# A change to a kernel

A Trainium2 kernel in raw Bass. Each change is traced through the code before it is run; then its result is given, and at the end why.

## The inputs

From the reference program:

~~~python
kernel_name = 'mk_gnn_resnorm_d2_gnn_r8_3e3e88'
~~~

The reference program's inputs, by name, type and shape:

~~~text
x: float32 [6250, 256]
src: int32 [200000]
dst: int32 [200000]
edge_attr_64: float32 [200000, 64]
edge_weight: float32 [200000]
L0_gnn_W_edge: float32 [64, 64]
L0_gnn_W_n2m: float32 [128, 256]
L0_gnn_Wq: float32 [128, 128]
L0_gnn_bq: float32 [128]
L0_gnn_Wk: float32 [128, 128]
L0_gnn_bk: float32 [128]
L0_gnn_Wv: float32 [128, 128]
L0_gnn_bv: float32 [128]
L0_gnn_We: float32 [128, 64]
L0_gnn_Wskip: float32 [128, 128]
L0_gnn_bskip: float32 [128]
L0_gnn_Wbeta: float32 [1, 384]
L0_gnn_W_m2n: float32 [256, 128]
L1_gnn_wq: float32 [256, 256]
L1_gnn_bq: float32 [256]
L1_gnn_wk: float32 [256, 256]
L1_gnn_bk: float32 [256]
L1_gnn_wv: float32 [256, 256]
L1_gnn_bv: float32 [256]
L1_gnn_ws: float32 [256, 256]
L1_gnn_bs: float32 [256]
L1_gnn_we: float32 [1, 1]
L1_gnn_be: float32 [1]
L1_gnn_g1: float32 [256]
L1_gnn_b1: float32 [256]
L1_gnn_g2: float32 [256]
L1_gnn_b2: float32 [256]
L1_gnn_w_ff1: float32 [256, 512]
L1_gnn_b_ff1: float32 [512]
L1_gnn_w_ff2: float32 [512, 256]
L1_gnn_b_ff2: float32 [256]
~~~

## The kernel

This version passes the check below. Parts that the changes do not touch are left out, as marked.

~~~python
from contextlib import ExitStack
import numpy as np
import concourse.bass as bass
from concourse import mybir
F32, BF16, I32 = mybir.dt.float32, mybir.dt.bfloat16, mybir.dt.int32
ALU = mybir.AluOpType
ACT = mybir.ActivationFunctionType
AX = mybir.AxisListType
P = 128
N, E, D = 6250, 200000, 256
DM, DR, HEADS = 128, 64, 4
OUTC = DM // HEADS
NW = 52
NP = NW * P
JT = 4
# ... lines 16 to 22 left out
NPAIR = NC * CH
# ... lines 24 to 27 left out
U = 4
EPS = 1e-5
def after(eng, sem, value):
    if not (isinstance(value, int) and value <= 0):
        eng.wait_ge(sem, value)
def stand_by(eng, gate, sem, value):
    if isinstance(value, int):
        after(eng, sem, value)
    else:
        eng.wait_ge(sem, value)
        eng.sem_inc(gate, 1)
def build(nc, a, out):
    ctx = ExitStack()
    with ctx:
        def sb(name, shape, dt=F32):
            return ctx.enter_context(nc.sbuf_tensor(name, shape, dt))
        def sem(name):
            return ctx.enter_context(nc.semaphore(name))
# ... lines 46 to 49 left out
        xr_d = dram("xr_d", (NW, P, DM))
        acc0_d = dram("acc0_d", (NW + NPAIR, P, DM + HEADS))
        x1_d = dram("x1_d", (NP, D))
        q1_d = dram("q1_d", (NW, P, 3 * (D + 1)), BF16)
        acc1_d = dram("acc1_d", (NW + NPAIR, P, D + 1))
        ident = sb("ident", [P, P])
# ... lines 56 to 62 left out
        minus_half = sb("minus_half", [P, 1])
# ... lines 64 to 70 left out
        w_beta = sb("w_beta", [P, 3, DM])
        w_m2n = sb("w_m2n", [P, D])
        w_q1 = sb("w_q1", [P, 2, D])
        b_q1 = sb("b_q1", [P, 2])
        w_k1t = sb("w_k1t", [P, 2, D + 1])
        w_v1 = sb("w_v1", [P, 2, D])
        w_s1 = sb("w_s1", [P, 2, D])
        w_f1 = sb("w_f1", [P, 2, 2 * D])
        b_f1 = sb("b_f1", [P, 4])
        w_f2 = sb("w_f2", [P, 4, D])
        rows1 = sb("vecs1", [P, 7, D])
        we_be = sb("we_be", [P, 2])
        BV, BS, G1, B1, G2, B2, BF2 = range(7)
# ... lines 84 to 99 left out
        ps = ctx.enter_context(nc.psum_tensor("ps", [P, 8, 512], F32))
# ... lines 101 to 152 left out
        nrow, nh, nh2 = slot_buffers(D), slot_buffers(D), slot_buffers(D)
        nT, nT2 = slot_buffers(4, P), slot_buffers(4, P)
        nbig, nxr = slot_buffers(4 * DM), slot_buffers(DM)
        nacc, nsum, nres = slot_buffers(D + 1), slot_buffers(D + 1), slot_buffers(D + 1)
        nden, nz, nst, nmv = slot_buffers(HEADS), slot_buffers(8), slot_buffers(6), slot_buffers(2)
        nve, nrs = slot_buffers(1), slot_buffers(1)
        nq = [sb(f"nq{b}", [P, 3, D + 1], BF16) for b in range(U)]
        s_w = sem("weights_loaded")
        s_sched = sem("sched_loaded")
        s_iota = sem("iotas_ready")
        s_zero = sem("zero_rows_ready")
        s_zst = sem("zeros_stored")
        s_cst = sem("constants_ready")
        s_win = sem("windows_ready")
        s_start = sem("starts_ready")
        s_stp = sem("starts_copied")
        s_begun = sem("begun_ready")
        s_pairs = sem("pairs_ready")
        s_tab = sem("tables_ready")
        s_wcp, s_wc = sem("edge_weight_product"), sem("edge_weight_ready")
        s_phase = sem("phase_done")
        phases = [0]
        def end_phase(eng, n):
            eng.drain().then_inc(s_phase, 1)
            eng.wait_ge(s_phase, 5 * n)
        def window(ap, w):
            return ap[bass.ds(w, 1)].rearrange("o p c -> (o p) c")
        def node_rows(ap, w):
            return ap[bass.ds(w * P, P), :]
        def slots(name):
            return [sem(f"{name}{b}") for b in range(U)]
        n0 = dict(load=slots("n0_loaded"), store=slots("n0_stored"), m=sem("n0_m"), mT=sem("n0_mT"),
# ... lines 185 to 196 stand in the diff
                     "acc", "go", "first")
            s = {x: sem(f"l{n}_{x}") for x in names}
            for x in ("ld_row", "ld_q", "ld_ea", "gathered", "stored"):
                s[x] = [sem(f"l{n}_{x}{b}") for b in range(2)]
            return s
        s_l = [edge_sems(0), edge_sems(1)]
        s_idx = [sem(f"ld_idx{st}") for st in range(CH)]
# ... lines 204 to 206 left out
        L0, L1 = Layer(), Layer()
        L0.s, L0.H, L0.D, L0.table, L0.q_d, L0.acc_d, L0.AW = s_l[0], HEADS, DM, kv_d, q0_d, acc0_d, DM + HEADS
        L1.s, L1.H, L1.D, L1.table, L1.q_d, L1.acc_d, L1.AW = s_l[1], 1, D, x1_d, q1_d, acc1_d, D + 1
        L0.QD, L1.QD = DM, D + 1
        L0.idx_before, L1.idx_before = 0, 16 * NC
        for L in (L0, L1):
            L.R = NI * L.H
        def chunks(eng, emit):
# ... lines 215 to 217 left out
            with eng.Fori(2, NC // 2) as k:
                emit(2 * k, 0, True, True)
                emit(2 * k + 1, 1, True, True)
            if NC % 2:
                emit(NC - 1, 0, True, True)
            emit(NC, NC % 2, False, True)
        def windows(eng, emit):
# ... lines 225 to 230 stand in the diff
            return ps[:, 2 * b:2 * b + 2, :].rearrange("p k n -> p (k n)")
        def e_ps(b):
            return ps[:, 2 * b + 1, :]
        def agg_ps(L, b):
            return ps[:, 4 + b, 0:L.AW]
        turn_ps = ps[:, 6, :]
        arr_ps, back_ps, so_ps = ps[:, 7, 0:P], ps[:, 7, P:P + 2 * NI], ps[:, 6, 3 * P:3 * P + HEADS]
        qb_ps = [ps[:, 7, 208 + 3 * NI * b:208 + 3 * NI * (b + 1)] for b in range(2)]
        @block.sync
        def _(sp):
            gate = sem("sp_gate")
            def wait(s, value):
                stand_by(sp, gate, s, value)
            sp.dma_start(sched[:, :, :], a["sched"]).then_inc(s_sched, 16)
# ... lines 245 to 254 left out
            for dst, src in loads:
                sp.dma_start(dst, src).then_inc(s_w, 16)
            assert len(loads) == N_WEIGHTS
            def node0(k):
                for b in range(U):
                    w = k * U + b
                    wait(n0["m"], w - U + 1)
                    sp.dma_start(nx[b][:, :, :], a["xT"][:, :, bass.ds(w * P, P)]).then_inc(n0["load"][b], 16)
                for b in range(U):
                    w = k * U + b
                    wait(n0["res"], w + 1)
                    sp.dma_start(node_rows(kv_d, w), nres[b][:, 0:2 * DM]).then_inc(n0["store"][b], 16)
                    sp.dma_start(window(q0_d, w), nq[b][:, :, 0:DM]).then_inc(n0["store"][b], 16)
                    sp.dma_start(window(xr_d, w), nxr[b][:, :]).then_inc(n0["store"][b], 16)
            windows(sp, node0)
            for b in range(U):
                sp.wait_ge(n0["store"][b], 48 * (NW // U))
            for n in range(2):
                sp.wait_ge(s_zst, 16 * 2 * NW)
            sp.wait_ge(s_tab, 1)
            end_phase(sp, 1)
            def edge_loads(L):
                s = L.s
                def load_idx(c, par):
                    wait(s["masked"], c - 1)
                    wait(s["go"], CH * (c - 1))
                    wait(s["gathered"][0], 64 * (CH // 2) * (c - 1))
                    wait(s["gathered"][1], 64 * (CH // 2) * (c - 1))
# ... lines 283 to 286 left out
                def load_rows(c, par, st):
# ... lines 288 to 290 left out
                    wait(s["oht"], g - 1)
                    if st == 2:
                        wait(s["first"], c + 1)
                    sp.dma_start(dst_row[b][:, :], a["dst_row"][bass.ds(t, 1), :].partition_broadcast(P))\
                      .then_inc(s["ld_row"][b], 16)
                    wait(s["q"], g - 1)
                    sp.dma_start(qw[b][:, :, 0:L.QD], window(L.q_d, w).rearrange("p (k n) -> p k n", k=3))\
                      .then_inc(s["ld_q"][b], 16)
                    if L is L0:
                        wait(s["e"], g - 1)
                        sp.dma_start(ea[b][0:DR, :], a["eaT"][:, bass.ds(t * SUPER, SUPER)])\
                          .then_inc(s["ld_ea"][b], 16)
                    else:
                        if st == 0:
                            wait(s["masked"], c - 1)
                        wait(s["ld_ea"][b], 16 * (CH // 2 * c + st // 2))
# ... lines 307 to 309 left out
                def emit(c, par, scores, sums):
                    if not scores:
                        return
                    if not sums:
                        load_idx(0, 0)
                    for st in range(CH):
                        load_rows(c, par, st)
                        if st == 2 and not (isinstance(c, int) and c == NC - 1):
                            load_idx(c + 1, 1 - par)
                chunks(sp, emit)
                for b in range(2):
# ... lines 321 to 358 stand in the diff
        def _(pool):
            pool.iota(iota_row[:, :], [[1, P]], base=0, channel_multiplier=0, allow_small_or_imprecise_dtypes=True)
            pool.iota(iota_col[:, :], [[0, 1]], base=0, channel_multiplier=1, allow_small_or_imprecise_dtypes=True)
            pool.iota(pair_no[:, :], [[1, NPAIR]], base=0, channel_multiplier=0, allow_small_or_imprecise_dtypes=True)
            for h in (HEADS, 1):
# ... lines 364 to 366 left out
            pool.memset(minus_half[:, :], -0.5)
# ... lines 368 to 394 left out
            for w in range(NW):
                pool.dma_start(acc0_d[w], zero_rows[:, 0:L0.AW]).then_inc(s_zst, 16)
                pool.dma_start(acc1_d[w], zero_rows[:, 0:L1.AW]).then_inc(s_zst, 16)
            end_phase(pool, 1)
            def gathers(L):
                s = L.s
                def emit(c, par, scores, sums):
                    for st in range(CH if scores else 0):
                        b, n = st % 2, CH // 2 * c + st // 2
                        pool.wait_ge(s_idx[st], L.idx_before + 16 * (c + 1))
                        after(pool, s["agg"], CH * (c - 2) + st + 1)
                        after(pool, s["gathered"][b], 64 * n)
                        pool.sem_inc(s["go"], 1)
                        for j in range(JT):
                            pool.indirect_dma_start(
                                out=rows[par][:, st, j, :], out_offset=None, in_=L.table,
# ... lines 411 to 430 stand in the diff
            def wait(s, value):
                stand_by(act, gate, s, value)
            act.wait_ge(s_wcp, 1)
            act.activation(w_c[0:DR, :], ps[0:DR, 7, 0:DM], ACT.Copy).then_inc(s_wc, 1)
            def node0(k):
                for b in range(U):
                    wait(n0["m"], U * k + b + 1)
                    wait(n0["big"], U * (k - 1) + b + 1)
                    act.activation(nT[b][:, 0, :], ps[:, 2 * b, 0:P], ACT.Copy).then_inc(n0["mT"], 1)
            windows(act, node0)
            end_phase(act, 1)
            def edge(L):
                s = L.s
                def spread_nodes(c, st):
                    g, b = CH * c + st, st % 2
                    wait(s["ld_row"][b], 16 * (CH // 2 * c + st // 2 + 1))
                    wait(s["q"], g - 1)
# ... lines 448 to 452 left out
                def edge_nodes(c, par, st):
                    b = st % 2
                    wait(s["agg"], CH * c + st - 1)
                    for j in range(JT):
                        act.activation(oh[b][:, j, :], iota_row[:, :], ACT.Abs, scale=-1.0, bias=rel[par][:, st, j:j + 1])
                def messages(c, par, st):
                    b = st % 2
                    pr = prob[par][:, st * JT:(st + 1) * JT, 0:L.H]
                    if L is L0:
                        act.activation(oh[b][:, :, :], oh[b][:, :, :], ACT.Relu, scale=-1.0, bias=ones[:, 0:1])
                        act.activation(msg[b][:, :, 0:L.AW].rearrange("p j (h c) -> p j h c", h=HEADS)[:, :, :, OUTC],
                                       pr, ACT.Copy).then_inc(s["msgp"], 1)
                    else:
                        wait(s["agg"], CH * c + st - 1)
                        for j in range(JT):
                            act.activation(msg[b][:, j, 0:D], rows[par][:, st, j, :], ACT.Copy, scale=pr[:, j, :])
                        act.activation(msg[b][:, :, D:D + 1], pr, ACT.Copy).then_inc(s["msgp"], 1)
                def store(c, st):
# ... lines 471 to 473 left out
                    act.dma_start(window(L.acc_d, w), acc[b][:, 0:L.AW]).then_inc(s["stored"][b], 16)
                def emit(c, par, scores, sums):
# ... lines 476 to 483 left out
                    if sums:
                        wait(s["turned"], past + 1)
                        act.activation(pen_r[0:L.R, 0:P], turn_ps[0:L.R, P:2 * P], ACT.Copy).then_inc(s["pens"], 1)
# ... lines 487 to 490 left out
                    if sums:
                        wait(s["shrink_in"], past + 1)
                        act.activation(shrink[0:L.H, :], shrink_in[0:L.H, :], ACT.Exp).then_inc(s["shrink"], 1)
                        wait(s["below"], past + 1)
                        wait(s["agg"], CH * (past - 1))
                        act.activation(prob[pp][:, :, 0:L.H], below[:, 0:L.R].rearrange("p (n h) -> p n h", h=L.H),
                                       ACT.Exp).then_inc(s["prob"], 1)
                        act.drain()
                    for st in range(2, CH):
# ... lines 500 to 504 left out
                        else:
# ... lines 506 to 508 left out
                            for m, r in enumerate(SUMMED[st] if sums else ()):
# ... lines 510 to 514 left out
                        for r in SUMMED[st - 1] if sums else ():
                            store(past, r)
                    if sums:
                        for r in SUMMED[CH - 1]:
                            store(past, r)
# ... lines 520 to 562 stand in the diff
            v.tensor_scalar(ident[:, :], iota_row[:, :], iota_col[:, 0:1], None, ALU.is_equal)
            v.tensor_scalar(tri[:, :], iota_row[:, :], iota_col[:, 0:1], None, ALU.is_gt)
            v.memset(ones[:, :], 1.0)
            v.drain().then_inc(s_cst, 1)
# ... lines 567 to 571 left out
            v.tensor_tensor(n_win[:, :], sched_f[:, :, 1], sched_f[:, :, 0], ALU.subtract)
            v.tensor_tensor(d_win[:, :], sched_f[:, :, 0], sched_f[:, :, 2], ALU.subtract)
# ... lines 574 to 593 left out
            v.tensor_scalar(base_tab[:, :], w_of[:, :], float(P), None, ALU.mult)
            v.tensor_scalar(node_tab[:, :], w_of[:, :], float(P), iota_col[:, 0:1], ALU.mult, ALU.add)
            v.memset(keep_tab[:, 0:1], 0.0)
            v.tensor_tensor(keep_tab[:, 1:NPAIR], w_of[:, 1:NPAIR], w_of[:, 0:NPAIR - 1], ALU.is_equal)
            v.scalar_tensor_tensor(save_of[:, :], pair_no[:, :], float(NW), w_of[:, :], ALU.add, ALU.subtract)
            v.drain()
            v.memset(save_of[:, NPAIR - 1:NPAIR], 0.0)
            v.drain()
            v.tensor_tensor(save_of[:, 0:NPAIR - 1], save_of[:, 0:NPAIR - 1], keep_tab[:, 1:NPAIR], ALU.mult)
            v.drain()
            v.tensor_tensor(save_of[:, :], save_of[:, :], w_of[:, :], ALU.add)
# ... lines 605 to 620 stand in the diff
            def node0(k):
                for b in range(U):
                    v.wait_ge(n0["big"], U * k + b + 1)
                    after(v, n0["store"][b], 48 * k)
                    proj = ps[:, 2 * b + 1, :]
                    v.tensor_tensor(nbig[b][:, 0:DM], proj[:, 0:DM], b_qkvs[:, 0:DM], ALU.add)
# ... lines 627 to 633 stand in the diff
                s, H, R = L.s, L.H, L.R
                def first_node(c, par):
                    v.wait_ge(s["ld_row"][0], 16 * (CH // 2 * c + 1))
                    v.tensor_tensor(rel_first[par][0:H, :], dst_row[0][0:H, 0:1], base_tab[0:H, bass.ds(CH * c, 1)],
                                    ALU.subtract).then_inc(s["first"], 1)
                def spread_nodes(c, st):
                    g, b, n = CH * c + st, st % 2, CH // 2 * c + st // 2
                    v.wait_ge(s["ld_row"][b], 16 * (n + 1))
                    after(v, s["q"], g - 1)
# ... lines 643 to 659 left out
                def dots(c, par, st):
# ... lines 661 to 663 left out
                    for j in range(JT):
                        i = v.tensor_tensor_reduce(
                            out=prod[:, j, :], in0=rows[par][:, st, j, :], in1=q_ps(L, b)[:, j * D:(j + 1) * D],
                            scale=1.0, scalar=0.0, op0=ALU.mult, op1=ALU.add,
                            accum_out=score[par][:, st * JT + j, 0:1])
# ... lines 669 to 742 left out
                def subtract(c, par):
# ... lines 744 to 747 left out
                    v.tensor_tensor(below[:, 0:R], biased[:, :, 0:H].rearrange("p n h -> p (n h)") if H == HEADS else
                                    biased[:, :, 0], turn_ps[:, 2 * P:2 * P + R], ALU.subtract).then_inc(s["below"], 1)
# ... lines 750 to 753 left out
                def weigh(c, par, st):
                    g, b = CH * c + st, st % 2
                    after(v, s["agg"], g - 1)
                    if L is L0:
                        v.wait_ge(s["prob"], c + 1)
                        m = msg[b][:, :, 0:L.AW].rearrange("p j (h c) -> p j h c", h=HEADS)[:, :, :, 0:OUTC]
                        v.tensor_tensor(m, rows[par][:, st, :, DM:2 * DM].rearrange("p j (h c) -> p j h c", h=HEADS),
                                        prob[par][:, st * JT:(st + 1) * JT, :].unsqueeze(3)
                                        .to_broadcast([P, JT, HEADS, OUTC]), ALU.mult).then_inc(s["msg"], 1)
# ... lines 763 to 773 left out
                def accumulate(c, st):
# ... lines 775 to 778 left out
                    v.scalar_tensor_tensor(acc[b][:, 0:L.AW], old[:, 0:L.AW], keep_tab[:, bass.ds(g, 1)], agg_ps(L, b),
                                           ALU.mult, ALU.add).then_inc(s["acc"], 1)
                def emit(c, par, scores, sums):
# ... lines 782 to 790 left out
                    for st in range(CH):
# ... lines 792 to 811 left out
                        if sums and st == 2:
                            shrink_sums(past)
                        for m, r in enumerate(SUMMED[st - 1] if sums and st else ()):
# ... lines 815 to 818 left out
                    if scores and L is L0:
                        scores_of(c, par, CH - 1)
                    if sums:
                        for r in SUMMED[CH - 1]:
                            accumulate(past, r)
                    v.drain()
# ... lines 825 to 923 stand in the diff
            def mm(out_, lhsT, rhs, first=True, last=True):
                return pe.matmul(out_, lhsT=lhsT, rhs=rhs, start=first, stop=last)
            pe.wait_ge(s_cst, 1)
            pe.wait_ge(s_win, 1)
            for gcol in range(SG):
                for m in range(gcol + 1):
                    i = mm(ps[:, 0, gcol:gcol + 1], tri[:, :] if m == gcol else ones[:, :], n_win[:, m:m + 1],
# ... lines 931 to 933 left out
            for bank, part in ((1, begun), (2, stepped)):
                for gcol in range(SG):
                    i = mm(ps[:, bank, 0:NPAIR], ones[:, :], part[:, gcol, :], gcol == 0, gcol == SG - 1)
            i.then_inc(s_pairs, 1)
            pe.wait_ge(s_w, 16 * N_WEIGHTS)
            mm(ps[0:DR, 7, 0:DM], w_edge[:, :], w_et[:, :]).then_inc(s_wcp, 1)
            pe.wait_ge(s_tab, 1)
            pe.wait_ge(s_wc, 1)
            def node0(k):
                for b in range(U):
                    pe.wait_ge(n0["load"][b], 16 * (k + 1))
# ... lines 945 to 947 left out
                    i.then_inc(n0["m"], 1)
                for b in range(U):
                    pe.wait_ge(n0["mT"], U * k + b + 1)
                    after(pe, n0["res"], U * (k - 1) + b + 1)
                    mm(ps[:, 2 * b + 1, :], nT[b][:, 0, :], w_qkvs[:, :]).then_inc(n0["big"], 1)
            windows(pe, node0)
            end_phase(pe, 1)
            def edge(L):
# ... lines 956 to 974 left out
                def turn(c):
# ... lines 976 to 979 left out
                    pe.transpose(turn_ps[0:R, P:2 * P], pn, ident[:, :]).then_inc(s["turned"], 1)
# ... lines 981 to 988 left out
                def turn_back(c):
                    stand_by(pe, gate, s["full"], c + 1)
                    pe.transpose(turn_ps[:, 2 * P:2 * P + R], full[0:R, :], ident[0:R, 0:R]).then_inc(s["fullT"], 1)
                    stand_by(pe, gate, s["so_in"], c + 1)
                    mm(so_ps[:, 0:H], first_oh[0:H, :], shrink_d[0:H, 0:H]).then_inc(s["so"], 1)
# ... lines 994 to 1001 left out
                def emit(c, par, scores, sums):
# ... lines 1003 to 1014 left out
                    if scores and L is L0:
                        front(c, par, 2)
                    if sums:
# ... lines 1018 to 1020 left out
                    for st in range(2, CH):
                        if scores and st + 1 < CH:
                            front(c, par, st + 1)
                        for r in SUMMED[st] if sums else ():
                            back(past, pp, r)
# ... lines 1026 to 1090 stand in the diff
    from concourse.bass_utils import run_bass_kernel_spmd
    def arr(v):
        return np.asarray(v)
    def halves(m):
        m = arr(m)
        return m.reshape(-1, P, m.shape[1]).transpose(1, 0, 2)
    x, src, dst = arr(x), arr(src), arr(dst)
# ... lines 1098 to 1106 left out
    before = np.full(EP, -1, dst.dtype)
# ... lines 1108 to 1142 left out
~~~

## The check

Each version is built for the chip and then run in the instruction-level simulator with its race detector on. The run must end, and the outputs must be finite and agree with the reference within bounds. A version can fail by a data race, a semaphore race, a deadlock, NaN or inf, wrong values, a read of memory that it has not written, or a refusal by the build. The simulator fills memory that was never written with NaN and refuses most reads of bytes that still belong to an earlier tile.

## Change 1, to the kernel above

~~~diff
--- before.py
+++ after.py
@@ -185,12 +185,14 @@
                   big=sem("n0_projected"), res=sem("n0_biased"))
         n1 = dict(load=slots("n1_loaded"), store=slots("n1_stored"), z=sem("n1_gate_sum"), en=sem("n1_gate_exp"),
                   mix=sem("n1_mixed"), tp=sem("n1_mixedT"), tc=sem("n1_mixedT_copied"), y=sem("n1_out"),
-                  var=sem("n1_var"), rstd=sem("n1_rstd"), x1=sem("n1_x1"), xt=sem("n1_x1T"), xc=sem("n1_x1T_copied"),
+                  x1=sem("n1_x1"), xt=sem("n1_x1T"), xc=sem("n1_x1T_copied"),
                   q=sem("n1_qT"), qc=sem("n1_qT_copied"), qk=sem("n1_qk"), split=sem("n1_split"))
         n2 = dict(load=slots("n2_loaded"), store=slots("n2_stored"), mean=sem("n2_attention"), tp=sem("n2_T"),
-                  tc=sem("n2_T_copied"), lin=sem("n2_linear"), var=sem("n2_var"), rstd=sem("n2_rstd"), x2=sem("n2_x2"),
+                  tc=sem("n2_T_copied"), lin=sem("n2_linear"), x2=sem("n2_x2"),
                   xt=sem("n2_x2T"), xc=sem("n2_x2T_copied"), u=sem("n2_up"), g=sem("n2_gelu"), f=sem("n2_ffn"),
                   res=sem("n2_result"))
+        roots1 = [(sem("n1_var"), sem("n1_rstd"))]
+        roots2 = [(sem(f"n2_var{r}"), sem(f"n2_rstd{r}")) for r in range(3)]
         def edge_sems(n):
             names = ("oht", "e", "q", "score", "masked", "turned", "pens", "ends", "arranged", "carries", "spreadback",
                      "full", "fullT", "below", "prob", "shrink_in", "shrink", "so_in", "so", "msg", "msgp", "agg",
@@ -225,6 +227,20 @@
             emit(0)
             with eng.Fori(1, NW // U) as k:
                 emit(k)
+        def pipeline(eng, *items):
+            def step(n, k, i):
+                for stage, lag in items:
+                    turn, slot = divmod(i - lag, U)
+                    if not isinstance(n, int) or 0 <= n - lag < NW:
+                        stage(n - lag, slot, k + turn)
+            lags = [lag for stage, lag in items]
+            for n in range(min(0, *lags), 2 * U):
+                step(n, 0, n)
+            with eng.Fori(2, NW // U - 1) as k:
+                for i in range(U):
+                    step(U * k + i, k, i)
+            for n in range(NW - U, NW + max(lags)):
+                step(n, 0, n)
         def q_ps(L, b):
             if L.H == HEADS:
                 return ps[:, 2 * b, :]
@@ -321,38 +337,33 @@
                     sp.wait_ge(s["stored"][b], 16 * NPAIR // 2)
             edge_loads(L0)
             end_phase(sp, 2)
-            def node1(k):
-                for b in range(U):
-                    w = k * U + b
-                    wait(n1["x1"], w - U + 1)
-                    sp.dma_start(nacc[b][:, 0:L0.AW], window(acc0_d, w)).then_inc(n1["load"][b], 16)
-                    sp.dma_start(nxr[b][:, :], window(xr_d, w)).then_inc(n1["load"][b], 16)
-                    sp.dma_start(nrow[b][:, :], node_rows(a["x"], w)).then_inc(n1["load"][b], 16)
-                for b in range(U):
-                    w = k * U + b
-                    wait(n1["x1"], w + 1)
-                    sp.dma_start(node_rows(x1_d, w), nres[b][:, 0:D]).then_inc(n1["store"][b], 16)
-                    wait(n1["split"], w + 1)
-                    sp.dma_start(window(q1_d, w).rearrange("p (k n) -> p k n", k=3), nq[b][:, :, :])\
-                      .then_inc(n1["store"][b], 16)
-            windows(sp, node1)
+            def n1_load(w, b, k):
+                wait(n1["x1"], w - U + 1)
+                sp.dma_start(nacc[b][:, 0:L0.AW], window(acc0_d, w)).then_inc(n1["load"][b], 16)
+                sp.dma_start(nxr[b][:, :], window(xr_d, w)).then_inc(n1["load"][b], 16)
+                sp.dma_start(nrow[b][:, :], node_rows(a["x"], w)).then_inc(n1["load"][b], 16)
+            def n1_store_x1(w, b, k):
+                wait(n1["x1"], w + 1)
+                sp.dma_start(node_rows(x1_d, w), nres[b][:, 0:D]).then_inc(n1["store"][b], 16)
+            def n1_store_q(w, b, k):
+                wait(n1["split"], w + 1)
+                sp.dma_start(window(q1_d, w).rearrange("p (k n) -> p k n", k=3), nq[b][:, :, :])\
+                  .then_inc(n1["store"][b], 16)
+            pipeline(sp, (n1_load, -2), (n1_store_x1, 1), (n1_store_q, 2))
             for b in range(U):
                 sp.wait_ge(n1["store"][b], 32 * (NW // U))
             end_phase(sp, 3)
             edge_loads(L1)
             end_phase(sp, 4)
-            def node2(k):
-                for b in range(U):
-                    w = k * U + b
-                    wait(n2["x2"], w - U + 1)
-                    sp.dma_start(nacc[b][:, :], window(acc1_d, w)).then_inc(n2["load"][b], 16)
-                    wait(n2["res"], w - U + 1)
-                    sp.dma_start(nrow[b][:, :], node_rows(x1_d, w)).then_inc(n2["load"][b], 16)
-                for b in range(U):
-                    w = k * U + b
-                    wait(n2["res"], w + 1)
-                    sp.dma_start(node_rows(out, w), nres[b][:, 0:D]).then_inc(n2["store"][b], 16)
-            windows(sp, node2)
+            def n2_load(w, b, k):
+                wait(n2["x2"], w - U + 1)
+                sp.dma_start(nacc[b][:, :], window(acc1_d, w)).then_inc(n2["load"][b], 16)
+                wait(n2["res"], w - U + 1)
+                sp.dma_start(nrow[b][:, :], node_rows(x1_d, w)).then_inc(n2["load"][b], 16)
+            def n2_store(w, b, k):
+                wait(n2["res"], w + 1)
+                sp.dma_start(node_rows(out, w), nres[b][:, 0:D]).then_inc(n2["store"][b], 16)
+            pipeline(sp, (n2_load, -1), (n2_store, 2))
             for b in range(U):
                 sp.wait_ge(n2["store"][b], 16 * (NW // U))
         @block.gpsimd
@@ -411,20 +422,18 @@
                                 in_offset=bass.IndirectOffsetOnAxis(ap=idx[par][:, st, j:j + 1], axis=0))\
                                 .then_inc(s["gathered"][b], 16)
                 chunks(pool, emit)
-            def root(n, k, count):
-                for b in range(U):
-                    pool.wait_ge(n["var"], count(k, b))
-                    pool.tensor_tensor(nrs[b][:, :], nve[b][:, :], minus_half[:, :], ALU.pow).then_inc(n["rstd"], 1)
+            def root(var_rstd):
+                def stage(w, b, k):
+                    pool.wait_ge(var_rstd[0], w + 1)
+                    pool.tensor_tensor(nrs[b][:, :], nve[b][:, :], minus_half[:, :], ALU.pow).then_inc(var_rstd[1], 1)
+                return stage
             gathers(L0)
             end_phase(pool, 2)
-            windows(pool, lambda k: root(n1, k, lambda k, b: U * k + b + 1))
+            pipeline(pool, (root(roots1[0]), 1))
             end_phase(pool, 3)
             gathers(L1)
             end_phase(pool, 4)
-            def roots(k):
-                for r in range(3):
-                    root(n2, k, lambda k, b: 3 * U * k + r * U + b + 1)
-            windows(pool, roots)
+            pipeline(pool, (root(roots2[0]), 1), (root(roots2[1]), 2), (root(roots2[2]), 2))
         @block.scalar
         def _(act):
             gate = sem("act_gate")
@@ -520,43 +529,41 @@
                 chunks(act, emit)
             edge(L0)
             end_phase(act, 2)
-            def node1(k):
-                for b in range(U):
-                    wait(n1["z"], U * k + b + 1)
-                    act.activation(nz[b][:, 3:4], nz[b][:, 2:3], ACT.Exp, scale=-1.0).then_inc(n1["en"], 1)
-                for b in range(U):
-                    wait(n1["tp"], U * k + b + 1)
-                    act.activation(nT[b][:, 0, :], ps[:, 2 * b, 0:P], ACT.Copy).then_inc(n1["tc"], 1)
-                for b in range(U):
-                    wait(n1["xt"], U * k + b + 1)
-                    act.activation(nT[b][:, 2:4, :], ps[:, 2 * b, 0:2 * P].rearrange("p (k n) -> p k n", k=2), ACT.Copy)\
-                       .then_inc(n1["xc"], 1)
-                for b in range(U):
-                    wait(n1["q"], U * k + b + 1)
-                    for m in range(2):
-                        i = act.activation(nT2[b][:, m, :], ps[:, 2 * b + 1, m * P:(m + 1) * P], ACT.Identity,
-                                           bias=b_q1[:, m:m + 1])
-                    i.then_inc(n1["qc"], 1)
-            windows(act, node1)
+            def n1_gate(w, b, k):
+                wait(n1["z"], w + 1)
+                act.activation(nz[b][:, 3:4], nz[b][:, 2:3], ACT.Exp, scale=-1.0).then_inc(n1["en"], 1)
+            def n1_mixedT(w, b, k):
+                wait(n1["tp"], w + 1)
+                act.activation(nT[b][:, 0, :], ps[:, 2 * b, 0:P], ACT.Copy).then_inc(n1["tc"], 1)
+            def n1_x1T(w, b, k):
+                wait(n1["xt"], w + 1)
+                act.activation(nT[b][:, 2:4, :], ps[:, 2 * b, 0:2 * P].rearrange("p (k n) -> p k n", k=2), ACT.Copy)\
+                   .then_inc(n1["xc"], 1)
+            def n1_qT(w, b, k):
+                wait(n1["q"], w + 1)
+                for m in range(2):
+                    i = act.activation(nT2[b][:, m, :], ps[:, 2 * b + 1, m * P:(m + 1) * P], ACT.Identity,
+                                       bias=b_q1[:, m:m + 1])
+                i.then_inc(n1["qc"], 1)
+            pipeline(act, (n1_gate, 0), (n1_x1T, 1), (n1_mixedT, 0), (n1_qT, 1))
             end_phase(act, 3)
             edge(L1)
             end_phase(act, 4)
-            def node2(k):
-                for b in range(U):
-                    wait(n2["tp"], U * k + b + 1)
-                    act.activation(nT[b][:, :, :], ps[:, 2 * b, :].rearrange("p (k n) -> p k n", k=4), ACT.Copy)\
-                       .then_inc(n2["tc"], 1)
-                for b in range(U):
-                    wait(n2["xt"], U * k + b + 1)
-                    act.activation(nT[b][:, 0:2, :], ps[:, 2 * b, 0:2 * P].rearrange("p (k n) -> p k n", k=2), ACT.Copy)\
-                       .then_inc(n2["xc"], 1)
-                for b in range(U):
-                    wait(n2["u"], U * k + b + 1)
-                    for m in range(4):
-                        i = act.activation(nT2[b][:, m, :], ps[:, 2 * b + 1, m * P:(m + 1) * P], ACT.Gelu_apprx_tanh,
-                                           bias=b_f1[:, m:m + 1])
-                    i.then_inc(n2["g"], 1)
-            windows(act, node2)
+            def n2_T(w, b, k):
+                wait(n2["tp"], w + 1)
+                act.activation(nT[b][:, :, :], ps[:, 2 * b, :].rearrange("p (k n) -> p k n", k=4), ACT.Copy)\
+                   .then_inc(n2["tc"], 1)
+            def n2_x2T(w, b, k):
+                wait(n2["xt"], w + 1)
+                act.activation(nT[b][:, 0:2, :], ps[:, 2 * b, 0:2 * P].rearrange("p (k n) -> p k n", k=2), ACT.Copy)\
+                   .then_inc(n2["xc"], 1)
+            def n2_gelu(w, b, k):
+                wait(n2["u"], w + 1)
+                for m in range(4):
+                    i = act.activation(nT2[b][:, m, :], ps[:, 2 * b + 1, m * P:(m + 1) * P], ACT.Gelu_apprx_tanh,
+                                       bias=b_f1[:, m:m + 1])
+                i.then_inc(n2["g"], 1)
+            pipeline(act, (n2_x2T, 1), (n2_gelu, 1), (n2_T, 0))
         @block.vector
         def _(v):
             v.wait_ge(s_iota, 1)
@@ -605,16 +612,17 @@
             v.drain()
             v.tensor_copy(tw_int[0:1, 2, :], save_of[0:1, :])
             v.drain().then_inc(s_tab, 1)
-            def each(op):
-                for b in range(U):
-                    op(b)
-                v.drain()
-            def split(n, src, scale, done):
-                each(lambda b: v.tensor_scalar(nq[b][:, 0, 0:n], src(b), scale, None, ALU.mult))
-                each(lambda b: v.scalar_tensor_tensor(nsum[b][:, 0:n], src(b), scale, nq[b][:, 0, 0:n],
-                                                      ALU.mult, ALU.subtract))
-                each(lambda b: v.tensor_copy(nq[b][:, 1, 0:n], nsum[b][:, 0:n]))
-                for b in range(U):
+            def split(slots, n, src, scale, done):
+                for b in slots:
+                    v.tensor_scalar(nq[b][:, 0, 0:n], src(b), scale, None, ALU.mult)
+                v.drain()
+                for b in slots:
+                    v.scalar_tensor_tensor(nsum[b][:, 0:n], src(b), scale, nq[b][:, 0, 0:n], ALU.mult, ALU.subtract)
+                v.drain()
+                for b in slots:
+                    v.tensor_copy(nq[b][:, 1, 0:n], nsum[b][:, 0:n])
+                v.drain()
+                for b in slots:
                     v.tensor_tensor(nq[b][:, 2, 0:n], nsum[b][:, 0:n], nq[b][:, 1, 0:n], ALU.subtract)\
                      .then_inc(done, 1)
             v.wait_ge(s_w, 16 * N_WEIGHTS)
@@ -627,7 +635,7 @@
                     v.tensor_tensor(nres[b][:, 0:2 * DM], proj[:, DM:3 * DM], b_qkvs[:, DM:3 * DM], ALU.add)
                     v.tensor_tensor(nxr[b][:, :], proj[:, 3 * DM:4 * DM], b_qkvs[:, 3 * DM:4 * DM], ALU.add)
                 v.drain()
-                split(DM, lambda b: nbig[b][:, 0:DM], OUTC ** -0.5, n0["res"])
+                split(range(U), DM, lambda b: nbig[b][:, 0:DM], OUTC ** -0.5, n0["res"])
             windows(v, node0)
             end_phase(v, 1)
             def edge(L):
@@ -825,99 +833,105 @@
                 chunks(v, emit)
             edge(L0)
             end_phase(v, 2)
-            def moments(n):
-                v.drain()
-                each(lambda b: v.bn_stats(nst[b][:, :], nh[b][:, :]))
-                each(lambda b: v.bn_aggr(nmv[b][:, :], nst[b][:, :]))
-                for b in range(U):
-                    v.tensor_scalar(nve[b][:, :], nmv[b][:, 1:2], EPS, None, ALU.add).then_inc(n["var"], 1)
+            def moments(b, var):
+                v.drain()
+                v.bn_stats(nst[b][:, :], nh[b][:, :])
+                v.drain()
+                v.bn_aggr(nmv[b][:, :], nst[b][:, :])
+                v.drain()
+                v.tensor_scalar(nve[b][:, :], nmv[b][:, 1:2], EPS, None, ALU.add).then_inc(var, 1)
             def normal(out_, b):
                 return v.tensor_scalar(out_, nh[b][:, :], nmv[b][:, 0:1], nrs[b][:, 0:1], ALU.subtract, ALU.mult)
-            def node1(k):
-                def heads(ap):
-                    return ap.rearrange("p (h c) -> p h c", h=HEADS)
-                def sums(b):
-                    return heads(nacc[b][:, 0:L0.AW])
-                mean = [nsum[b][:, 0:DM] for b in range(U)]
-                less = [nbig[b][:, 0:DM] for b in range(U)]
-                mixed = [nbig[b][:, DM:2 * DM] for b in range(U)]
-                for b in range(U):
-                    v.wait_ge(n1["load"][b], 48 * (k + 1))
-                each(lambda b: v.tensor_scalar(nden[b][:, :], sums(b)[:, :, OUTC], 1e-16, None, ALU.add))
-                each(lambda b: v.reciprocal(nden[b][:, :], nden[b][:, :]))
-                each(lambda b: v.tensor_tensor(heads(mean[b]), sums(b)[:, :, 0:OUTC],
-                                               nden[b][:, :].unsqueeze(2).to_broadcast([P, HEADS, OUTC]), ALU.mult))
-                each(lambda b: v.tensor_tensor(less[b], mean[b], nxr[b][:, :], ALU.subtract))
-                for m in range(3):
-                    for b in range(U):
-                        i = v.tensor_tensor_reduce(
-                            out=mixed[b], in0=(mean[b], nxr[b][:, :], less[b])[m], in1=w_beta[:, m, :], scale=1.0,
-                            scalar=nz[b][:, m - 1:m] if m else 0.0, op0=ALU.mult, op1=ALU.add,
-                            accum_out=nz[b][:, m:m + 1])
-                        if m == 2:
-                            i.then_inc(n1["z"], 1)
-                    v.drain()
-                v.wait_ge(n1["en"], U * (k + 1))
-                each(lambda b: v.tensor_scalar(nz[b][:, 4:5], nz[b][:, 3:4], 1.0, None, ALU.add))
-                each(lambda b: v.reciprocal(nz[b][:, 5:6], nz[b][:, 4:5]))
-                each(lambda b: v.tensor_scalar(nz[b][:, 6:7], nz[b][:, 5:6], -1.0, None, ALU.mult))
-                for b in range(U):
-                    v.scalar_tensor_tensor(mixed[b], less[b], nz[b][:, 6:7], mean[b], ALU.mult, ALU.add)\
-                     .then_inc(n1["mix"], 1)
-                for b in range(U):
-                    v.wait_ge(n1["y"], U * k + b + 1)
-                    v.tensor_tensor(nh[b][:, :], nrow[b][:, :], ps[:, 2 * b + 1, 0:D], ALU.add)
-                moments(n1)
-                for b in range(U):
-                    v.wait_ge(n1["rstd"], U * k + b + 1)
-                    after(v, n1["store"][b], 32 * k)
-                    normal(nres[b][:, 0:D], b).then_inc(n1["x1"], 1)
-                v.wait_ge(n1["qk"], U * (k + 1))
-                split(D + 1, lambda b: ps[:, 2 * b, 0:D + 1], D ** -0.5, n1["split"])
-            windows(v, node1)
+            def heads(ap):
+                return ap.rearrange("p (h c) -> p h c", h=HEADS)
+            mean = [nsum[b][:, 0:DM] for b in range(U)]
+            less = [nbig[b][:, 0:DM] for b in range(U)]
+            mixed = [nbig[b][:, DM:2 * DM] for b in range(U)]
+            def n1_mean(w, b, k):
+                v.wait_ge(n1["load"][b], 48 * (k + 1))
+                sums = heads(nacc[b][:, 0:L0.AW])
+                v.tensor_scalar(nden[b][:, :], sums[:, :, OUTC], 1e-16, None, ALU.add)
+                v.drain()
+                v.reciprocal(nden[b][:, :], nden[b][:, :])
+                v.drain()
+                v.tensor_tensor(heads(mean[b]), sums[:, :, 0:OUTC],
+                                nden[b][:, :].unsqueeze(2).to_broadcast([P, HEADS, OUTC]), ALU.mult)
+                v.drain()
+                v.tensor_tensor(less[b], mean[b], nxr[b][:, :], ALU.subtract)
+                for m, part in enumerate((mean[b], nxr[b][:, :], less[b])):
+                    v.drain()
+                    i = v.tensor_tensor_reduce(
+                        out=mixed[b], in0=part, in1=w_beta[:, m, :], scale=1.0,
+                        scalar=nz[b][:, m - 1:m] if m else 0.0, op0=ALU.mult, op1=ALU.add, accum_out=nz[b][:, m:m + 1])
+                i.then_inc(n1["z"], 1)
+            def n1_mix(w, b, k):
+                v.wait_ge(n1["en"], w + 1)
+                v.tensor_scalar(nz[b][:, 4:5], nz[b][:, 3:4], 1.0, None, ALU.add)
+                v.drain()
+                v.reciprocal(nz[b][:, 5:6], nz[b][:, 4:5])
+                v.drain()
+                v.tensor_scalar(nz[b][:, 6:7], nz[b][:, 5:6], -1.0, None, ALU.mult)
+                v.drain()
+                v.scalar_tensor_tensor(mixed[b], less[b], nz[b][:, 6:7], mean[b], ALU.mult, ALU.add)\
+                 .then_inc(n1["mix"], 1)
+            def n1_residual(w, b, k):
+                v.wait_ge(n1["y"], w + 1)
+                v.tensor_tensor(nh[b][:, :], nrow[b][:, :], ps[:, 2 * b + 1, 0:D], ALU.add)
+                moments(b, roots1[0][0])
+            def n1_norm(w, b, k):
+                v.wait_ge(roots1[0][1], w + 1)
+                after(v, n1["store"][b], 32 * k)
+                normal(nres[b][:, 0:D], b).then_inc(n1["x1"], 1)
+            def n1_split(w, b, k):
+                v.wait_ge(n1["qk"], w + 1)
+                split([b], D + 1, lambda b: ps[:, 2 * b, 0:D + 1], D ** -0.5, n1["split"])
+            pipeline(v, (n1_residual, 1), (n1_mean, 0), (n1_norm, 1), (n1_mix, 0), (n1_split, 2))
             end_phase(v, 3)
             edge(L1)
             end_phase(v, 4)
-            def node2(k):
-                for b in range(U):
-                    v.wait_ge(n2["load"][b], 32 * (k + 1))
-                each(lambda b: v.tensor_scalar(nden[b][:, 0:1], nacc[b][:, D:D + 1], 1e-12, None, ALU.max))
-                each(lambda b: v.reciprocal(nden[b][:, 1:2], nden[b][:, 0:1]))
-                for b in range(U):
-                    v.tensor_scalar(nsum[b][:, :], nacc[b][:, :], nden[b][:, 1:2], None, ALU.mult)\
-                     .then_inc(n2["mean"], 1)
-                each(lambda b: v.tensor_tensor(nh2[b][:, :], nrow[b][:, :], rows1[:, BS, :], ALU.add))
-                each(lambda b: v.scalar_tensor_tensor(nh2[b][:, :], rows1[:, BV, :], nsum[b][:, D:D + 1], nh2[b][:, :],
-                                                      ALU.mult, ALU.add))
-                def rooted(r):
-                    v.wait_ge(n2["rstd"], 3 * U * k + (r + 1) * U)
-                for b in range(U):
-                    v.wait_ge(n2["lin"], U * k + b + 1)
-                    v.tensor_tensor(nh[b][:, :], nh2[b][:, :], ps[:, 2 * b + 1, 0:D], ALU.add)
-                moments(n2)
-                rooted(0)
-                each(lambda b: normal(nh2[b][:, :], b))
-                each(lambda b: v.tensor_tensor(nh2[b][:, :], nh2[b][:, :], rows1[:, G1, :], ALU.mult))
-                for b in range(U):
-                    v.tensor_tensor(nh2[b][:, :], nh2[b][:, :], rows1[:, B1, :], ALU.add).then_inc(n2["x2"], 1)
-                v.drain()
-                each(lambda b: v.tensor_tensor(nbig[b][:, 0:D], nh2[b][:, :], rows1[:, BF2, :], ALU.add))
-                for b in range(U):
-                    v.wait_ge(n2["f"], U * k + b + 1)
-                    v.tensor_tensor(nh[b][:, :], nbig[b][:, 0:D], ps[:, 2 * b, 0:D], ALU.add)
-                moments(n2)
-                rooted(1)
-                each(lambda b: normal(nh2[b][:, :], b))
-                each(lambda b: v.tensor_tensor(nh2[b][:, :], nh2[b][:, :], rows1[:, G2, :], ALU.mult))
-                each(lambda b: v.tensor_tensor(nh2[b][:, :], nh2[b][:, :], rows1[:, B2, :], ALU.add))
-                for b in range(U):
-                    v.tensor_tensor(nh[b][:, :], nh2[b][:, :], nrow[b][:, :], ALU.add)
-                moments(n2)
-                rooted(2)
-                for b in range(U):
-                    after(v, n2["store"][b], 16 * k)
-                    normal(nres[b][:, 0:D], b).then_inc(n2["res"], 1)
-            windows(v, node2)
+            def n2_mean(w, b, k):
+                v.wait_ge(n2["load"][b], 32 * (k + 1))
+                v.tensor_scalar(nden[b][:, 0:1], nacc[b][:, D:D + 1], 1e-12, None, ALU.max)
+                v.tensor_tensor(nh2[b][:, :], nrow[b][:, :], rows1[:, BS, :], ALU.add)
+                v.drain()
+                v.reciprocal(nden[b][:, 1:2], nden[b][:, 0:1])
+                v.drain()
+                v.tensor_scalar(nsum[b][:, :], nacc[b][:, :], nden[b][:, 1:2], None, ALU.mult).then_inc(n2["mean"], 1)
+                v.drain()
+                v.scalar_tensor_tensor(nh2[b][:, :], rows1[:, BV, :], nsum[b][:, D:D + 1], nh2[b][:, :],
+                                       ALU.mult, ALU.add)
+                v.drain()
+            def n2_attended(w, b, k):
+                v.wait_ge(n2["lin"], w + 1)
+                v.tensor_tensor(nh[b][:, :], nh2[b][:, :], ps[:, 2 * b + 1, 0:D], ALU.add)
+                moments(b, roots2[0][0])
+            def n2_norm1(w, b, k):
+                v.wait_ge(roots2[0][1], w + 1)
+                normal(nh2[b][:, :], b)
+                v.drain()
+                v.tensor_tensor(nh2[b][:, :], nh2[b][:, :], rows1[:, G1, :], ALU.mult)
+                v.drain()
+                v.tensor_tensor(nh2[b][:, :], nh2[b][:, :], rows1[:, B1, :], ALU.add).then_inc(n2["x2"], 1)
+            def n2_forward(w, b, k):
+                v.tensor_tensor(nbig[b][:, 0:D], nh2[b][:, :], rows1[:, BF2, :], ALU.add)
+                v.drain()
+                v.wait_ge(n2["f"], w + 1)
+                v.tensor_tensor(nh[b][:, :], nbig[b][:, 0:D], ps[:, 2 * b, 0:D], ALU.add)
+                moments(b, roots2[1][0])
+            def n2_norm2(w, b, k):
+                v.tensor_tensor(nbig[b][:, 0:D], nrow[b][:, :], rows1[:, B2, :], ALU.add)
+                v.wait_ge(roots2[1][1], w + 1)
+                normal(nh2[b][:, :], b)
+                v.drain()
+                v.tensor_tensor(nh2[b][:, :], nh2[b][:, :], rows1[:, G2, :], ALU.mult)
+                v.drain()
+                v.tensor_tensor(nh[b][:, :], nh2[b][:, :], nbig[b][:, 0:D], ALU.add)
+                moments(b, roots2[2][0])
+            def n2_norm3(w, b, k):
+                v.wait_ge(roots2[2][1], w + 1)
+                after(v, n2["store"][b], 16 * k)
+                normal(nres[b][:, 0:D], b).then_inc(n2["res"], 1)
+            pipeline(v, (n2_attended, 1), (n2_forward, 2), (n2_norm1, 1), (n2_norm2, 2), (n2_mean, 0), (n2_norm3, 2))
         @block.tensor
         def _(pe):
             gate = sem("pe_gate")
@@ -1026,65 +1040,62 @@
                 chunks(pe, emit)
             edge(L0)
             end_phase(pe, 2)
-            def node1(k):
-                for b in range(U):
-                    pe.wait_ge(n1["mix"], U * k + b + 1)
-                    pe.transpose(ps[:, 2 * b, 0:P], nbig[b][:, DM:2 * DM], ident[:, :]).then_inc(n1["tp"], 1)
-                for b in range(U):
-                    pe.wait_ge(n1["tc"], U * k + b + 1)
-                    mm(ps[:, 2 * b + 1, 0:D], nT[b][:, 0, :], w_m2n[:, :]).then_inc(n1["y"], 1)
-                for b in range(U):
-                    pe.wait_ge(n1["x1"], U * k + b + 1)
+            def n1_mixedT(w, b, k):
+                pe.wait_ge(n1["mix"], w + 1)
+                pe.transpose(ps[:, 2 * b, 0:P], nbig[b][:, DM:2 * DM], ident[:, :]).then_inc(n1["tp"], 1)
+            def n1_out(w, b, k):
+                pe.wait_ge(n1["tc"], w + 1)
+                mm(ps[:, 2 * b + 1, 0:D], nT[b][:, 0, :], w_m2n[:, :]).then_inc(n1["y"], 1)
+            def n1_x1T(w, b, k):
+                pe.wait_ge(n1["x1"], w + 1)
+                for m in range(2):
+                    i = pe.transpose(ps[:, 2 * b, m * P:(m + 1) * P], nres[b][:, m * P:(m + 1) * P], ident[:, :])
+                i.then_inc(n1["xt"], 1)
+            def n1_qT(w, b, k):
+                pe.wait_ge(n1["xc"], w + 1)
+                for f in range(2):
                     for m in range(2):
-                        i = pe.transpose(ps[:, 2 * b, m * P:(m + 1) * P], nres[b][:, m * P:(m + 1) * P], ident[:, :])
-                    i.then_inc(n1["xt"], 1)
-                for b in range(U):
-                    pe.wait_ge(n1["xc"], U * k + b + 1)
-                    for f in range(2):
-                        for m in range(2):
-                            i = mm(ps[:, 2 * b + 1, f * P:(f + 1) * P], w_q1[:, m, f * P:(f + 1) * P], nT[b][:, 2 + m, :],
-                                   m == 0, m == 1)
-                    i.then_inc(n1["q"], 1)
-                for b in range(U):
-                    pe.wait_ge(n1["qc"], U * k + b + 1)
-                    after(pe, n1["split"], U * (k - 1) + b + 1)
-                    for m in range(2):
-                        i = mm(ps[:, 2 * b, 0:D + 1], nT2[b][:, m, :], w_k1t[:, m, :], m == 0, m == 1)
-                    i.then_inc(n1["qk"], 1)
-            windows(pe, node1)
+                        i = mm(ps[:, 2 * b + 1, f * P:(f + 1) * P], w_q1[:, m, f * P:(f + 1) * P], nT[b][:, 2 + m, :],
+                               m == 0, m == 1)
+                i.then_inc(n1["q"], 1)
+            def n1_qk(w, b, k):
+                pe.wait_ge(n1["qc"], w + 1)
+                for m in range(2):
+                    i = mm(ps[:, 2 * b, 0:D + 1], nT2[b][:, m, :], w_k1t[:, m, :], m == 0, m == 1)
+                i.then_inc(n1["qk"], 1)
+            pipeline(pe, (n1_x1T, 1), (n1_mixedT, 0), (n1_qT, 1), (n1_out, 0), (n1_qk, 1))
             end_phase(pe, 3)
             edge(L1)
             end_phase(pe, 4)
-            def node2(k):
-                for b in range(U):
-                    pe.wait_ge(n2["mean"], U * k + b + 1)
-                    for m in range(4):
-                        src = nsum[b] if m < 2 else nrow[b]
-                        i = pe.transpose(ps[:, 2 * b, m * P:(m + 1) * P], src[:, m % 2 * P:(m % 2 + 1) * P], ident[:, :])
-                    i.then_inc(n2["tp"], 1)
-                for b in range(U):
-                    pe.wait_ge(n2["tc"], U * k + b + 1)
-                    for m in range(4):
-                        i = mm(ps[:, 2 * b + 1, 0:D], nT[b][:, m, :], (w_v1 if m < 2 else w_s1)[:, m % 2, :], m == 0, m == 3)
-                    i.then_inc(n2["lin"], 1)
-                for b in range(U):
-                    pe.wait_ge(n2["x2"], U * k + b + 1)
+            def n2_T(w, b, k):
+                pe.wait_ge(n2["mean"], w + 1)
+                for m in range(4):
+                    part = nsum[b] if m < 2 else nrow[b]
+                    i = pe.transpose(ps[:, 2 * b, m * P:(m + 1) * P], part[:, m % 2 * P:(m % 2 + 1) * P], ident[:, :])
+                i.then_inc(n2["tp"], 1)
+            def n2_lin(w, b, k):
+                pe.wait_ge(n2["tc"], w + 1)
+                for m in range(4):
+                    i = mm(ps[:, 2 * b + 1, 0:D], nT[b][:, m, :], (w_v1 if m < 2 else w_s1)[:, m % 2, :], m == 0, m == 3)
+                i.then_inc(n2["lin"], 1)
+            def n2_x2T(w, b, k):
+                pe.wait_ge(n2["x2"], w + 1)
+                for m in range(2):
+                    i = pe.transpose(ps[:, 2 * b, m * P:(m + 1) * P], nh2[b][:, m * P:(m + 1) * P], ident[:, :])
+                i.then_inc(n2["xt"], 1)
+            def n2_up(w, b, k):
+                pe.wait_ge(n2["xc"], w + 1)
+                for f in range(4):
                     for m in range(2):
-                        i = pe.transpose(ps[:, 2 * b, m * P:(m + 1) * P], nh2[b][:, m * P:(m + 1) * P], ident[:, :])
-                    i.then_inc(n2["xt"], 1)
-                for b in range(U):
-                    pe.wait_ge(n2["xc"], U * k + b + 1)
-                    for f in range(4):
-                        for m in range(2):
-                            i = mm(ps[:, 2 * b + 1, f * P:(f + 1) * P], w_f1[:, m, f * P:(f + 1) * P], nT[b][:, m, :],
-                                   m == 0, m == 1)
-                    i.then_inc(n2["u"], 1)
-                for b in range(U):
-                    pe.wait_ge(n2["g"], U * k + b + 1)
-                    for m in range(4):
-                        i = mm(ps[:, 2 * b, 0:D], nT2[b][:, m, :], w_f2[:, m, :], m == 0, m == 3)
-                    i.then_inc(n2["f"], 1)
-            windows(pe, node2)
+                        i = mm(ps[:, 2 * b + 1, f * P:(f + 1) * P], w_f1[:, m, f * P:(f + 1) * P], nT[b][:, m, :],
+                               m == 0, m == 1)
+                i.then_inc(n2["u"], 1)
+            def n2_down(w, b, k):
+                pe.wait_ge(n2["g"], w + 1)
+                for m in range(4):
+                    i = mm(ps[:, 2 * b, 0:D], nT2[b][:, m, :], w_f2[:, m, :], m == 0, m == 3)
+                i.then_inc(n2["f"], 1)
+            pipeline(pe, (n2_x2T, 1), (n2_up, 1), (n2_T, 0), (n2_down, 1), (n2_lin, 0))
 N_WEIGHTS = 17
 def kernel(x, src, dst, edge_attr_64, edge_weight, **w):
     import concourse.bacc as bacc
~~~

### Trace

1. The hunks, in order.
- Semaphores: `var`/`rstd` leave `n1` and `n2`; `roots1` (one pair) and `roots2` (three pairs) appear.
- `pipeline(eng, *items)`: software pipeline with a lag per stage.
- SP: node1 and node2 loads and stores become stages on nacc, nxr, nrow, nres, nq.
- Pool: `root` becomes a stage factory on nve, nrs.
- ACT: copies, Exp and Gelu become stages on nz, nT, nT2 and PSUM banks 2b, 2b+1.
- DVE: `each` goes, `split` takes a slot list, `moments` takes one slot, node1 and node2 become stages.
- PE: the same; `after(pe, n1["split"], ...)` before the qk matmul is removed.

2. Does `pipeline` visit each window once with the right slot and turn? U=4, NW=52. The head runs n from min(0, lags) to 7, `Fori(2, 12)` covers n=8..47, and the tail runs n=48..51+max lag. With lag -2, n=-2 gives w=0, slot 0, turn 0; k=2, i=0 gives w=10 from `divmod(2, 4)` = (0, 2), hence slot 2, turn 2. With lag 2, k=2, i=0 gives `divmod(-2, 4)` = (-1, 2), hence w=6, slot 2, turn 1. The last loop step with lag -2 reaches w=49, so the missing bounds test inside the loop does no harm; the tail then does 50 and 51 and `0 <= n - lag < NW` drops the rest. Tail n=53, lag 2 gives w=51. Each slot gets 13 turns, which agrees with `32 * (NW // U)` and `16 * (NW // U)`.

3. Semaphore count: four removed, eight added. The full list is partly unseen, but the visible families (12, 21, 19 and 8 for the node phases, roughly 35 for each edge layer, some twenty others) stay below the 256 on the core, of which some are reserved. Names such as `n2_var0` are new and distinct.

4. Can node1 deadlock? At step n the queues are:
- DVE: residual(n-1), mean(n), norm(n-1), mix(n), split(n-2).
- ACT: gate(n), x1T(n-1), mixedT(n), qT(n-1).
- PE: x1T(n-1), mixedT(n), qT(n-1), out(n), qk(n-1).
- Pool: root(n-1). SP: load(n+2), store_x1(n-1), store_q(n-2).

residual(n-1) needs out(n-1), from the previous step. mean(n) needs load(n), which SP issued at step n-2. mix(n) needs gate(n), first on ACT and needing only mean(n). norm(n-1) needs Pool's root(n-1). PE x1T then runs, ACT x1T, PE mixedT after mix, PE qT, ACT mixedT, PE out, ACT qT, PE qk. split(n-2) needs qk(n-2), a step earlier. load(n+2) waits for x1 >= n-1, which norm(n-2) supplied at step n-1. norm(w) waits for store `32 * k`; store_q(w-4) is issued at step w-2 while norm(w) is at w+1. No arrow points to a later step.

5. The removed PE wait: does qk(w+4) overwrite bank 2b while split(w) reads it? More exactly, the first new write there is mixedT(w+4). It has `pe.wait_ge(n1["mix"], w + 1)`. On DVE, split(w) runs at step w+2; its PSUM reads are its first two operations, each followed by `v.drain()`, and mix(w+4) comes at step w+4. So mix(w+4) implies those reads finished, and qk follows later on PE.

6. Other PSUM reuse in node1. x1T writes 2b after ACT read mixedT: tc, out, y, residual, x1. qT overwrites y in 2b+1 after x1(w), after `moments` drained residual's read. qk overwrites x1T after xc. out(w+4) overwrites q after qc(w), awaited by qk(w). Different slots have different banks, so simultaneous engines do not meet in one bank.

7. Node1 SBUF. `mean[b]` and split share nsum[b]: mean(w) is last read by mix(w) at step w, split(w) writes at w+2, mean(w+4) at w+4, with drains between. `mixed[b]` is rewritten by mean(w+4) after residual(w) saw y(w), which follows PE's transpose. nres[b] is rewritten by norm(w+4): PE's x1T read precedes qk(w), awaited by split(w), and both stores are awaited. nq is protected by the same store wait. nacc, nxr and nrow are reloaded after x1(w-4), issued after drained reads. nT and nT2 are rewritten after tp, xt or q of the new window, behind the old matmuls, which the Trainium skill says complete in program order.

8. Same-engine DVE hazards, since its engine page says a pipeline flush alone does not secure a read after write. mean drains before every dependent operation and before each reduction, whose scalar is nz column m-1. mix drains between columns 4, 5 and 6; its column 3 comes through `en`. `moments` drains before stats, aggregate and the nve add. norm reads nmv after the drain before nve, and nrs through rstd. split drains between its four operations.

9. Is DMA counting sound? load[b] takes 48 per turn, and the next turn is issued only after x1(w-4), beyond DVE's wait. store[b] receives two DMAs per turn; DVE waits for all 32k before permitting another. A partial count cannot satisfy either wait.

10. Node2 order at step n: DVE attended(n-1), forward(n-2), norm1(n-1), norm2(n-2), mean(n), norm3(n-2); PE x2T(n-1), up(n-1), T(n), down(n-1), lin(n); ACT x2T(n-1), gelu(n-1), T(n); Pool root0(n-1), root1(n-2), root2(n-2); SP load(n+1), store(n-2). attended needs lin of step n-1 and forward needs down of step n-1. Pool's order matches DVE's var order exactly. load(n), at step n-1, needs x2 and res up to window n-4; norm3(n-4) ran at n-2. No cycle.

11. Node2's shared nve/nrs/nmv: can root1 consume the wrong variance? In slot w, var0 comes at w+1 and var1 at w+2 after norm1 awaited rstd0; var2 comes after norm2 awaited rstd1. Each has its own semaphore and w+1 count, so interleaving windows cannot satisfy the wrong root.

12. nh2: norm1's last add has no drain, and forward reads nh2 one step later. mean in between ends in `v.drain()`; at the tail, norm2's drains serve (n=52: norm1(51), then norm2(50) drains; n=53 forward(51)). norm2 overwrites nh2 after f(w), hence after PE's x2T. nbig: forward's read is drained by `moments` before norm2 writes nrow+B2 into it; that value is read after two drains. nrow survives until res(w), awaited before its reload.

13. Node2 PSUM: T(w+4) follows mean(w+4), after forward(w)'s drained read of 2b; lin(w+4) follows g(w) through down(w); up follows x2, hence attended; down follows xc. nsum is rewritten after lin(w).

14. Operands are unchanged in kind: GpSimd touches SBUF only, and DVE takes one PSUM input at most. The bias add in norm2 is only reassociated. Unseen edge code might use `each`; the printed lines do not show it.

15. Forecast: no fault was found. The riskiest access is PE's mixedT(w+4) into bank 2b without the split wait; `pe.wait_ge(n1["mix"], w + 1)` after split's drains closes it. The version should pass.

Verdict before the run: it passes the check (chance of passing: 90 in 100).

### Result

The version passed the check.

## Why change 1 passed

A near version failed with a data race:

~~~text
RaceCondition: Single-core race (core 0)
READ(rows0) without proper synchronization with prior op WRITE(rows0) which is DVE instruction #12487, but this READ is only synchronized with DVE instructions through #12486.
Prior Instruction I-16718 : DVE TensorScalarPtr out=[dt.float32@rows0_set+1536:[[8192, 128], [1, 256]]] in=[dt.float32@vecs1_set:[[1792, 128], [1, 256]], dt.float32@rows0_set+6146:[[8192, 128], [1, 1]], dt.float32@rows0_set+1536:[[8192, 128], [1, 256]]] op0=AluOpType.mult reverse0=False op1=AluOpType.add reverse1=False apply_transpose=False is_tensor_scalar_addr=False is_scalar_tensor_tensor=True is_tensor_tensor_scan=False negate_second_output=False 
[cut]
~~~

From that version to this one:

~~~diff
--- before.py
+++ after.py
@@ -901,4 +901,5 @@
                 v.scalar_tensor_tensor(nh2[b][:, :], rows1[:, BV, :], nsum[b][:, D:D + 1], nh2[b][:, :],
                                        ALU.mult, ALU.add)
+                v.drain()
             def n2_attended(w, b, k):
                 v.wait_ge(n2["lin"], w + 1)
~~~

The weakest place is the hand-over of `nh2[b]` from `n2_mean` to `n2_attended`, two stages on one DVE queue. The last write in `n2_mean` is the `scalar_tensor_tensor` into `nh2[b]`. `n2_attended(w)` begins one pipeline step later and reads `nh2[b]`.

Its wait on `n2["lin"]` does not cover that write. `lin` goes back through `tc` and `tp` to `n2["mean"]`, which is incremented on the `nsum` multiplication, before the write. For windows 0 and 1 nothing lies between the stages but that wait; later only `n2_norm3(n-2)`, which has no drain. The closing `v.drain()` of `n2_mean` orders the pair.

The near version lacks exactly that drain. The message names the unsynchronized write as a DVE `TensorScalarPtr` with `vecs1`, a one-column scalar and in-place output, which is this operation, and says the read reaches only the DVE instruction before it. The reader is cut off; it is likely the add in `n2_attended`.

The rule comes from the message, and the Trainium skill's VectorE page agrees that the automatic pipeline flush does not make a same-engine read after write safe. In the old kernel the `each` around this write ended with `v.drain()`. The page measured one intervening DVE operation as enough; the message demands explicit ordering. The near version on a chip: not run.

The trace in hindsight. The forecast was right. Step 12 came nearest: it cites the closing drain, "mean in between ends in `v.drain()`", but only for norm1's add before `n2_forward`. It never asks whether `n2_attended` may read the value that `n2_mean` has just written, and step 8 checks same-engine hazards only for node1. So the pass was reached without closing the place that the near version shows to be fragile, and step 15 names a different access as riskiest. Step 14 leaves open whether left-out edge code uses `each`, and step 3 rests on a partly unseen semaphore list; the successful build and run settle both.

To carry over. When loops over slots, each closed by a drain, become separate pipeline stages on one DVE queue, check the last write of every stage against the next stage that reads it, and check whether the semaphore chain in between starts before or after that write.
